# A change to a kernel

A Trainium2 kernel in raw Bass. Each change is traced through the code before it is run; then its result is given, and at the end why.

## The inputs

From the reference program:

~~~python
kernel_name = 'mk_decoder_preln_d2_seqx_r4_7da46f'
~~~

The reference program's inputs, by name, type and shape:

~~~text
x: float32 [2, 1024, 256]
ctx_1024: float32 [2, 154, 256]
mask_BxSxS2_bk1: bool [2, 1024, 154]
L0_attn_Wq: float32 [256, 512]
L0_attn_Wk: float32 [256, 1024]
L0_attn_Wv: float32 [256, 512]
L0_attn_Wb: float32 [256, 8]
L0_attn_Wa: float32 [256, 4]
L0_attn_Wg: float32 [256, 256]
L0_attn_Wo: float32 [256, 256]
L0_attn_A_log: float32 [4]
L0_attn_dt_bias: float32 [4]
L0_attn_wq_conv: float32 [512, 4]
L0_attn_wk_conv: float32 [1024, 4]
L0_attn_wv_conv: float32 [512, 4]
L0_attn_o_norm_weight: float32 [64]
L0_xattn_Wq: float32 [1024, 256]
L0_xattn_bq: float32 [1024]
L0_xattn_Wkv: float32 [2048, 256]
L0_xattn_bkv: float32 [2048]
L0_xattn_Wo: float32 [256, 1024]
L0_xattn_bo: float32 [256]
L0_ffn_Wg: float32 [256, 8]
L0_ffn_W1: float32 [8, 256, 1024]
L0_ffn_b1: float32 [8, 1024]
L0_ffn_W2: float32 [8, 1024, 256]
L0_ffn_b2: float32 [8, 256]
L1_attn_Wqkv: float32 [768, 256]
L1_attn_Wproj: float32 [256, 256]
L1_attn_bproj: float32 [256]
L1_xattn_Wq: float32 [256, 256]
L1_xattn_bq: float32 [256]
L1_xattn_Wk: float32 [256, 256]
L1_xattn_bk: float32 [256]
L1_xattn_Wv: float32 [256, 256]
L1_xattn_bv: float32 [256]
L1_xattn_Wo: float32 [256, 256]
L1_xattn_bo: float32 [256]
L1_ffn_gate_w: float32 [32, 256]
L1_ffn_gate_bias: float32 [32]
L1_ffn_expert_gate: float32 [32, 128, 256]
L1_ffn_expert_up: float32 [32, 128, 256]
L1_ffn_expert_down: float32 [32, 256, 128]
L1_ffn_shared_gate: float32 [256, 256]
L1_ffn_shared_up: float32 [256, 256]
L1_ffn_shared_down: float32 [256, 256]
~~~

## The kernel

This version passes the check below. Parts that the changes do not touch are left out, as marked.

~~~python
from contextlib import ExitStack
import numpy as np
import concourse.bass as bass
from concourse import mybir
F32 = mybir.dt.float32
F32R = mybir.dt.float32r
BF16 = mybir.dt.bfloat16
I32 = mybir.dt.int32
U8 = mybir.dt.uint8
ALU = mybir.AluOpType
ACT = mybir.ActivationFunctionType
AX = mybir.AxisListType.X
P = 128
# ... lines 14 to 40 left out
def constant_arrays():
# ... lines 42 to 46 left out
    c["ident"] = np.eye(P, dtype=f)
    c["ones"] = np.ones((P, P), f)
# ... lines 49 to 64 left out
    c["earlier"] = np.repeat(np.tril(np.ones((NG, NG), f), -1).reshape(1, NG * NG), P, 0)
# ... lines 66 to 91 left out
        self.ap, self.filled, self.emptied, self.n, self.at = ap, filled, emptied, 0, {}
# ... lines 93 to 109 left out
def program(nc, a, out, stages="ABCDEF"):
    _, at, _, _ = constant_arrays()
    with ExitStack() as ctx:
# ... lines 113 to 121 left out
        banks = [Bank(ctx.enter_context(nc.psum_tensor(f"bank{i}", [P, 512], F32))[:, :],
                      sem(f"bank{i}_filled"), sem(f"bank{i}_emptied")) for i in range(8)]
# ... lines 124 to 139 left out
        ident, ones = const("ident"), const("ones")
# ... lines 141 to 199 left out
        def plan_ln(s, bank=None):
# ... lines 201 to 250 left out
        def ln_pe(t, s):
# ... lines 252 to 256 left out
            for m in range(2):
                for c in range(KD):
                    i = t.e.transpose(b.ap[:, (c * 2 + m) * P:(c * 2 + m + 1) * P],
                                      normed_row(k, n2, m)[:, c * P:(c + 1) * P], ident)
# ... lines 261 to 302 left out
        def plan_route(s, bank=None):
# ... lines 304 to 354 left out
        def route_pe(t, s):
# ... lines 356 to 366 left out
            else:
# ... lines 368 to 371 left out
                i = t.e.matmul(all_, ones, flat(ro.before), start=False, stop=h == 0, skip_group_check=True)
                if h:
                    first = ro.upto[:, 0, :, NTH - 1]
                    t.e.matmul(all_.rearrange("p (b n) -> p b n", b=NB4), ones, bc(first, NTH),
                               start=False, stop=True, skip_group_check=True)
                    counts_ = b.ap[:, NTH * NB4:(NTH + 1) * NB4]
                    t.e.matmul(counts_, ones, first, start=True, stop=False, skip_group_check=True)
                    i = t.e.matmul(counts_, ones, ro.upto[:, 1, :, NTH - 1], start=False, stop=True, skip_group_check=True)
# ... lines 380 to 415 left out
                v.step(v.e.tensor_tensor(flat(c1), flat(c1), const("earlier").unsqueeze(1).broadcast_to([P, NTH, NG * NG]), ALU.mult)); v.settle()
# ... lines 417 to 505 left out
        def stage_a(sx):
# ... lines 507 to 768 left out
            def tensor(t):
                for s in order:
# ... lines 771 to 816 left out
                    elif what == "rows":
                        t.wait_ge(gate_dve.sem, gate_dve.at[2,])
                        free(t, *s)
                        t.e.transpose(b.ap[:, 0:P], line(G), ident).then_inc(b.filled, 1)
                    elif what == "kt":
# ... lines 822 to 824 left out
                        for h in range(H):
                            i = t.e.transpose(heads(b.ap, DK)[:, h, :], KQ[n % 2][:, cc, h, 0:B * R], ident)
                        i.then_inc(b.filled, 1)
                    elif what == "qn":
# ... lines 829 to 831 left out
                        for pr in range(2):
                            for h in range(H):
                                i = t.e.matmul(b.ap[:, pr * H + h:pr * H + h + 1], qsq[:, pr, h].rearrange("p b t -> p (b t)"), ones[:, 0:1], start=True, stop=True,
                                               skip_group_check=True)
                        i.then_inc(b.filled, 1)
                    elif what == "vt":
# ... lines 838 to 841 left out
                        for v in range(2):
                            i = t.e.transpose(b.ap[:, v * P:(v + 1) * P], Vv[n % 2][:, v, cc, :, :], ident)
# ... lines 844 to 952 left out
                    elif what == "ot":
# ... lines 954 to 956 left out
                        for j in range(KD):
                            i = t.e.transpose(b.ap[:, j * P:(j + 1) * P], flat(gt[:, p % 2])[:, j * P:(j + 1) * P], ident)
# ... lines 959 to 1289 left out
                        g_.e.tensor_tensor(e_, e_, const("after").unsqueeze(1).broadcast_to([P, CB * H, R]),
                                           ALU.add).then_inc(shifted.sem, 1)
# ... lines 1292 to 1326 left out
        def stage_b(sx):
# ... lines 1328 to 1456 left out
            def tensor(t):
                for s in order:
# ... lines 1459 to 1506 left out
                    elif what == "turn":
# ... lines 1508 to 1511 left out
                        for par in range(2):
                            for j in range(2):
                                for hf in range(2):
                                    for half, rows_ in enumerate(halves):
                                        b = at[s + (half,)]
                                        i = t.e.transpose(by_head(b.ap)[:, par, j, hf, :],
                                                          Pm[u % NPB][rows_, par, j, hf * HALF:(hf + 1) * HALF],
                                                          ident[rows_, rows_], tile_position=(rows_.start, 0))
# ... lines 1520 to 1683 left out
        def stage_c(sx):
# ... lines 1685 to 1763 left out
                    counted.mark(s[1], 0)
                    counted.mark(s[1], 1)
                elif what == "code":
                    coded.mark(*s[1:])
                    continue
                elif what == "split":
                    high_done.mark(s[1])
                    (split_done if on_pool(s[1]) else low_done).mark(s[1])
                    continue
                elif what == "pick":
                    index_ready.mark(s[1])
                elif what == "turn":
                    ex_high.mark(*s[1:])
                elif what == "up":
                    hidden.mark(*s[1:])
                elif what == "scatter":
                    continue
                elif what == "offset":
                    offset.mark(s[1])
                    continue
                elif what == "down":
                    if s[2] == FT - 1:
                        for half in range(2):
                            weighed.mark(s[1], 2 * half)
                            banks[3 + half].turn("C", "down", s[1])
                    else:
                        used.mark(*s[1:])
                    continue
                i = {"logits": 2, "flip": 6, "digit": 3, "ties": 4, "ranks": 5, "pick": 7}.get(what)
                if what == "up":
                    i = (s[1] * FT + s[2]) % 3
                elif what == "turn":
                    i = 5 + s[2] // 2
                at[s] = banks[i]
                banks[i].turn(*k)
            for c in (tied, tied, turned, listed):
                c.mark()
            x_done["C"] = [(scattered, 16 * SB * NE0)]
            filled = lambda e, *s: e.wait_ge(at[s].filled, at[s].at[("C",) + s])
            emptied = lambda e, *s: e.wait_ge(at[s].emptied, at[s].at[("C",) + s])
            free = lambda e, *s: e.wait_ge(at[s].emptied, at[s].at[("C",) + s] - 1)
            down_filled = lambda e, e_, half: e.wait_ge(banks[3 + half].filled, banks[3 + half].at["C", "down", e_])
            down_emptied = lambda e, e_, half: e.wait_ge(banks[3 + half].emptied, banks[3 + half].at["C", "down", e_])
            def fetch(y, u):
                e_, cols = u // 4, slice(u % 4 * FF // 4, (u % 4 + 1) * FF // 4)
                y.e.dma_start(w1(raw[u % NR]), a["c_w1"][e_][:, cols].rearrange("(k p) n -> p k n", p=P)).then_inc(wt_in[u % NR], 16)
                y.e.dma_start(w2(raw[u % NR]), a["c_w2"][e_][cols, :].rearrange("(f p) n -> p f n", p=P)).then_inc(wt_in[u % NR], 16)
            def down_part(e, j):
                e_, f = parts[j]
                if f == FT - 1:
                    down_filled(e, e_, 1)
                else:
                    e.wait_ge(used.sem, used.at[e_, f])
            def split(e, u):
                done = split_done if on_pool(u) else low_done
                e.wait_ge(done.sem, done.at[u,])
            last_part = lambda u: (u + 1) * FH - 1
            def sync(y):
                y.e.dma_start(wg[:, :, :], by_rows("c_wg")).then_inc(g_in, 16)
                for u in range(NR):
                    for used_, count in (values_used if u < NR // 2 else b_split):
                        y.wait_ge(used_, count)
                    fetch(y, u)
                for n2 in range(NT // 2):
                    out_emptied(y, "B", 2 * n2)
                    out_emptied(y, "B", 2 * n2 + 1)
                    y.e.dma_start(dram(summed, n2), X[:, 2 * n2:2 * n2 + 2, :]).then_inc(x_out, 16)
                    y.wait_ge(xn_ready.sem, xn_ready.at["C", n2])
                    y.e.dma_start(dram(normed, n2), xn[:, place_of("C", n2)]).then_inc(stored[place_of("C", n2)], 16)
                y.e.dma_start(b1[:, :], a["c_b1"]).then_inc(v_in, 16)
                y.e.dma_start(b2[:, :, :], a["c_b2"].unsqueeze(0).broadcast_to([P, NE0, D])).then_inc(v_in, 16)
                y.e.dma_start(wd[:, 0:KD * 3 * D].rearrange("p (k n) -> p k n", k=KD), by_rows("d_wqkv")).then_inc(weights_in["D"], 16)
                y.e.dma_start(wd[:, KD * 3 * D:KD * 4 * D].rearrange("p (k n) -> p k n", k=KD), by_rows("d_wo")).then_inc(weights_in["D"], 16)
                for u in range(NR, NU):
                    split(y, u - NR)
                    fetch(y, u)
                y.wait_ge(scattered, 16 * SB * NE0)
                for n2 in range(NT // 2):
                    y.e.dma_start(X[:, 2 * n2:2 * n2 + 2, :], dram(summed, n2)).then_inc(x_back[n2], 16)
            def three(t, out_, lhsT, rhs, first, last):
# ... lines 1844 to 1849 stand in the diff
                    if what in ("code", "split", "norm", "scatter", "offset"):
                        continue
                    if what == "ln":
                        ln_pe(t, s)
                        continue
                    if what == "down":
                        _, e_, f = s
                        w, h = [w2(wp[(e_ * FT + f) // FH % NW][:, x]) for x in range(2)], hp[(e_ * FT + f) % NH_]
                        emptied(t, "up", e_, f)
                        for m in range(SB):
                            half = banks[3 + m // 2]
                            if f == 0 and m % 2 == 0:
                                t.wait_ge(half.emptied, half.at["C", "down", e_] - 1)
                            cols = slice(m * P, (m + 1) * P)
                            i = three(t, half.ap[:, m % 2 * D:(m % 2 + 1) * D], (h[:, 0, cols], h[:, 1, cols]),
                                      [x[:, f % FH, :] for x in w], f == 0 and m % 2 == 0, f == FT - 1)
                            if f == FT - 1 and m % 2:
                                i.then_inc(half.filled, 1)
                        if f < FT - 1:
                            i.then_inc(used.sem, 1)
                        continue
                    free(t, *s)
                    if what == "logits":
                        t.wait_ge(g_in, 16)
                        for n2 in range(NT // 2):
                            ln_emptied(t, "C", n2)
                        for j in range(KD):
                            for q in range(4):
                                i = t.e.matmul(b.ap[32 * q:32 * q + 32, :], wg[:, j, :], XT[:, j, q * 4 * P:(q + 1) * 4 * P],
                                               start=j == 0, stop=j == KD - 1, tile_position=(0, 32 * q), skip_group_check=True)
                    elif what == "flip":
                        emptied(t, "logits")
                        for q in range(4):
                            i = t.e.transpose(b.ap[:, q * P:(q + 1) * P], ST[:, q * P:(q + 1) * P], ident)
                    elif what == "digit":
                        for n in range(NT):
# ... lines 1886 to 1896 stand in the diff
                        for n in range(NT):
                            t.wait_ge(coded.sem, coded.at[e_, 4 * n // NT])
# ... lines 1899 to 1904 stand in the diff
                        for j in range(2):
                            for k in range(KD):
                                i = t.e.transpose(b.ap[:, (k * 2 + j) * P:(k * 2 + j + 1) * P],
                                                  ex[e_ % 2][:, m + j, k * P:(k + 1) * P], ident)
                    elif what == "up":
                        _, e_, f = s
                        emptied(t, "turn", e_, 0)
                        emptied(t, "turn", e_, 2)
                        u = (e_ * FT + f) // FH
                        split(t, u)
                        w = [w1(wp[u % NW][:, x]) for x in range(2)]
                        cols = slice(f % FH * P, (f % FH + 1) * P)
                        for k in range(KD):
                            i = three(t, b.ap, [x[:, k, cols] for x in w], [exT[e_ % 2][:, x, k, :] for x in range(2)],
                                      k == 0, k == KD - 1)
                    i.then_inc(b.filled, 1)
            def vector(v):
                fence(v, "C")
                for s in order:
                    what, b = s[0], at.get(s)
                    if what == "norm":
                        ln_dve(v, s)
                    elif what == "logits":
                        v.step(v.e.memset(th[:, :], 0.0))
                        v.step(v.e.memset(onesb[:, :], 1.0))
                        v.step(v.e.memset(resets[:], 1.0)); v.settle()
                        v.step(v.e.memset(resets[:, :, :, 0], 0.0))
                        v.step(v.e.tensor_scalar(later[:, :], const("tri"), -1.0, None, ALU.add)); v.settle()
                    elif what == "flip":
                        filled(v, *s)
                        v.e.tensor_scalar(SN[:].rearrange("p (q c) e -> p q c e", q=4),
                                          b.ap.rearrange("p (c q e) -> p q c e", c=4, q=4)[:, :, :, 0:NE0],
                                          1.0, None, ALU.add).then_inc(b.emptied, 1)
                        emptied(v, *s)
                        v.e.reciprocal(SN[:], SN[:]).then_inc(turned.sem, 1)
                        v.wait_ge(turned.sem, 1)
                    elif what == "digit":
                        i = s[1]
                        v.step(v.e.tensor_tensor(cands[:].bitcast(I32), bc(digits[:, i, :], NE0).bitcast(I32),
                                                 th[:, :].unsqueeze(1).broadcast_to([P, NT3 + 1, NE0]).bitcast(I32),
                                                 ALU.bitwise_or)); v.settle()
                        if i:
                            filled(v, "digit", i - 1)
                        for half in range(2):
                            tiles = slice(CUT, NT) if half else slice(0, CUT)
                            nt_ = tiles.stop - tiles.start
                            v.e.tensor_tensor(ges[:, tiles], SN[:, tiles].unsqueeze(2)
                                              .broadcast_to([P, nt_, NT3, NE0]),
                                              cands[:, 1:].unsqueeze(1).broadcast_to([P, nt_, NT3, NE0]),
                                              ALU.is_ge).then_inc(counted.sem, 1)
                        v.wait_ge(counted.sem, counted.at[i, 1])
                        filled(v, *s)
                        v.e.scalar_tensor_tensor(cands[:, 1:], b.ap[:, 0:NT3 * NE0].rearrange("p (v e) -> p v e", v=NT3), float(CAP),
                                                 cands[:, 1:], ALU.is_ge, ALU.mult).then_inc(b.emptied, 1)
                        emptied(v, *s)
                        v.step(v.e.tensor_reduce(th[:, :], cands[:].rearrange("p v e -> p e v"), AX, ALU.max)); v.settle()
                    elif what == "ties":
                        v.wait_ge(turned.sem, 2)
                        for k, op in enumerate((ALU.is_gt, ALU.is_equal)):
                            v.e.tensor_tensor(marks[:, k], S[:], bc(th[:, :], NT), op).then_inc(tied.sem, 1)
                        filled(v, *s)
                        v.e.tensor_tensor_scan(both(cum), both(resets), b.ap[:, 0:2 * P], 0.0, ALU.mult, ALU.add).then_inc(b.emptied, 1)
                        emptied(v, *s)
                        v.step(v.e.tensor_scalar(room[:, :], cum[:, 0, :, NT - 1], -1.0, float(CAP), ALU.mult, ALU.add)); v.settle()
                    elif what == "ranks":
                        filled(v, *s)
                        v.e.tensor_tensor(both(cum), both(cum), b.ap[:, 0:2 * P], ALU.add).then_inc(b.emptied, 1)
                        emptied(v, *s)
                        v.wait_ge(tied.sem, tied.n)
                        v.step(v.e.tensor_tensor(least[:], cum[:, 1], bc(room[:, :], NT), ALU.min)); v.settle()
                        v.step(v.e.tensor_tensor(cum[:, 1], cum[:, 1], bc(room[:, :], NT), ALU.is_le)); v.settle()
                        v.step(v.e.tensor_tensor(marks[:, 1], marks[:, 1], cum[:, 1], ALU.mult))
                        v.step(v.e.tensor_tensor(rk_, rk_, least[:], ALU.add)); v.settle()
                        v.step(v.e.tensor_tensor(marks[:, 0], marks[:, 0], marks[:, 1], ALU.add)); v.settle()
                        v.step(v.e.tensor_tensor(rk_, rk_, marks[:, 0], ALU.mult)); v.settle()
                        v.step(v.e.tensor_scalar(rk_, rk_, -1.0 - MID, None, ALU.add)); v.settle()
                    elif what == "code":
                        _, e_, q = s
                        v.wait_ge(iota_ready, 1)
                        if e_:
# ... lines 1985 to 2113 left out
        def stage_d(sx):
# ... lines 2115 to 2208 left out
            def tensor(t):
                for s in order:
# ... lines 2211 to 2216 left out
                    if what == "turn":
# ... lines 2218 to 2220 left out
                        for r in range(2):
                            t.wait_ge(weighted.sem, weighted.at[g, 2 * h + r])
                            for j in range(2):
                                for kt in tiles(g // 2):
                                    for half, rows_ in enumerate(halves):
                                        b = at[s + (half,)]
                                        i = t.e.transpose(by_group(b.ap)[:, r, j, kt, :],
                                                          Pm[of(g, 2 * h + r)][rows_, j, kt * P:(kt + 1) * P],
                                                          ident[rows_, rows_], tile_position=(rows_.start, 0))
# ... lines 2230 to 2241 left out
                    elif what == "keys":
                        _, n, kq = s
                        t.wait_ge(rotated.sem, rotated.at[n,])
                        for m in range(NQ4):
                            i = t.e.transpose(b.ap[:, m * P:(m + 1) * P],
                                              qk[n % 2][:, kq, m * 4:(m + 1) * 4, :].rearrange("p h d -> p (h d)"), ident)
# ... lines 2248 to 2280 left out
                    elif what == "across":
                        g = s[1]
                        emptied(t, "mix", g)
                        for j in range(2):
                            i = t.e.transpose(b.ap[:, j * P:(j + 1) * P], OT[g % 2][:, j, :], ident)
                    elif what == "flip":
# ... lines 2287 to 2289 left out
                        for j in range(KD):
                            i = t.e.transpose(b.ap[:, j * P:(j + 1) * P], flat[:, j * P:(j + 1) * P], ident)
# ... lines 2292 to 2458 left out
        def stage_e(sx):
            t_ = lambda name, shape, dt=F32: sb("e_" + name, shape, dt, ctx=sx)
# ... lines 2461 to 2589 left out
            def tensor(t):
                t.wait_ge(w_in, 144)
                for s in order:
# ... lines 2593 to 2604 left out
                    if what == "turn":
# ... lines 2606 to 2608 left out
                        for r in range(2):
                            t.wait_ge(weighted.sem, weighted.at[g, 2 * h + r])
                            for j in range(2):
                                for hf in range(2):
                                    for half, rows_ in enumerate(halves):
                                        b = at[s + (half,)]
                                        i = t.e.transpose(by_group(b.ap)[:, r, j, hf, :],
                                                          Pm[of(g, 2 * h + r)][rows_, j, hf * HALF:(hf + 1) * HALF],
                                                          ident[rows_, rows_], tile_position=(rows_.start, 0))
# ... lines 2618 to 2671 left out
                    elif what == "across":
                        g = s[1]
                        emptied(t, "mix", g)
                        for j in range(2):
                            i = t.e.transpose(b.ap[:, j * P:(j + 1) * P], OT[g % 2][:, j, :], ident)
                    elif what == "flip":
# ... lines 2678 to 2680 left out
                        for j in range(KD):
                            i = t.e.transpose(b.ap[:, j * P:(j + 1) * P], flat[:, j * P:(j + 1) * P], ident)
# ... lines 2683 to 2823 left out
        def stage_f(sx):
# ... lines 2825 to 3006 left out
            def tensor(t):
                for s in order:
# ... lines 3009 to 3015 left out
                    elif what == "list":
                        free(t, *s)
                        route_emptied(t, "inverse", 1)
                        t.e.transpose(b.ap[:, 0:P], ro.whole, ident).then_inc(b.filled, 1)
                    elif what == "turn":
# ... lines 3021 to 3023 left out
                        for k in range(KD):
                            for m in range(2):
                                i = t.e.transpose(b.ap[:, (k * 2 + m) * P:(k * 2 + m + 1) * P],
                                                  ex[tile % 2][:, 2 * h + m, k * P:(k + 1) * P], ident)
# ... lines 3028 to 3060 left out
            def schedule(v, piece):
# ... lines 3062 to 3079 left out
                if piece == 0:
# ... lines 3081 to 3085 left out
                    v.step(v.e.tensor_tensor_scan(cum[:, :], ones[:, 0:NB4], full[:, :], 0.0, ALU.mult, ALU.add)); v.settle()
                elif piece == 1:
                    runs(0, NBIG, BIG, cum[:, :], None)
                elif piece == 2:
# ... lines 3090 to 3097 left out
                    v.step(v.e.tensor_tensor_scan(cum[:, :], ones[:, 0:NB4], full[:, :], 0.0, ALU.mult, ALU.add)); v.settle()
# ... lines 3099 to 3323 left out
    wide, _, masks, small = constant_arrays()
# ... lines 3325 to 3373 left out
~~~

## The check

Each version is built for the chip and then run in the instruction-level simulator with its race detector on. The run must end, and the outputs must be finite and agree with the reference within bounds. A version can fail by a data race, a semaphore race, a deadlock, NaN or inf, wrong values, a read of memory that it has not written, or a refusal by the build. The simulator fills memory that was never written with NaN and refuses most reads of bytes that still belong to an earlier tile. The race detector takes semaphore waits and drains, with what follows from them, as order. Queue order serves between TensorE's matmuls and transposes, except in the row-tile case below; on another engine it does not order a compute instruction's write after an earlier compute instruction's read, whatever the distance. It also counts as data races, when nothing orders them, two engines on one PSUM bank and 32-partition quadrant, reads included; two matmuls from different row tiles of one tiling mode into one bank and quadrant; and two Pool instructions in which different Q7 cores both read or both write the same 16 partitions, the cores being counted from each operand's start partition. A wait on an engine's compute instruction covers its earlier compute instructions. Most reads of SBUF or PSUM bytes last written under another tensor's name are refused, padding included.

## Change 1, to the kernel above

~~~diff
--- before.py
+++ after.py
@@ -1844,6 +1844,9 @@
                 for n, (x, y) in enumerate(((1, 0), (0, 1), (0, 0))):
                     i = t.e.matmul(out_, lhsT[x], rhs[y], start=first and n == 0, stop=last and n == 2, skip_group_check=True)
                 return i
+            def keep_running(t, n):
+                for _ in range(n):
+                    t.e.matmul(banks[0].ap[:, 0:P], ident, ones, start=True, stop=True, skip_group_check=True)
             def tensor(t):
                 for s in order:
                     what, b = s[0], at.get(s)
@@ -1886,11 +1889,17 @@
                             t.wait_ge(counted.sem, counted.at[s[1], int(n >= CUT)])
                             i = t.e.matmul(b.ap[:, 0:NT3 * NE0], onesb[:, :], ges[:, n].rearrange("p v e -> p (v e)"),
                                            start=n == 0, stop=n == NT - 1, skip_group_check=True)
+                        i.then_inc(b.filled, 1)
+                        keep_running(t, 5)
+                        continue
                     elif what == "ties":
                         t.wait_ge(tied.sem, tied.n)
                         i = t.e.matmul(b.ap[:, 0:2 * P], ones, both(marks), start=True, stop=True, skip_group_check=True)
                     elif what == "ranks":
                         i = t.e.matmul(b.ap[:, 0:2 * P], later[:, :], both(marks), start=True, stop=True, skip_group_check=True)
+                        i.then_inc(b.filled, 1)
+                        keep_running(t, 12)
+                        continue
                     elif what == "pick":
                         e_ = s[1]
                         t.wait_ge(listed.sem, listed.n)
@@ -1899,6 +1908,10 @@
                             for m in range(SB):
                                 i = t.e.matmul(b.ap[:, m * 5:m * 5 + 5], oh[:, n, m * P:(m + 1) * P], info[:, e_, n, :],
                                                start=n == 0 and m == 0, stop=n == NT - 1, skip_group_check=True)
+                        if e_ < 2:
+                            i.then_inc(b.filled, 1)
+                            keep_running(t, 16)
+                            continue
                     elif what == "turn":
                         _, e_, m = s
                         t.wait_ge(gathered[e_ % 2][m // 2], 16 * 2 * (e_ // 2 + 1))
~~~

### Trace

**Step 1. The diff, hunk by hunk.**
- Hunk 1 adds `keep_running(t, n)` to stage C: n matmuls into `banks[0].ap[:, 0:P]`, stationary `ident`, moving `ones`, `start=True, stop=True`, with no wait and no increment.
- Hunk 2, "digit": the increment of `b.filled` moves into the branch, 5 extra matmuls follow, then `continue`.
- Hunk 2, "ranks": the same shape, with 12 extra matmuls.
- Hunk 3, "pick": for `e_ < 2` the same shape, with 16 extra matmuls; larger `e_` falls through to the shared increment.
- No tile, semaphore or `turn` count is added. The only new destination is PSUM bank 0, columns 0 to 127, all four quadrants.

**Step 2. Are the semaphore counts still the same?** The shared tail of the loop is `i.then_inc(b.filled, 1)`. In "digit", `i` is the last matmul, n = NT - 1, and the new line increments the same `b.filled` once before `continue` skips the tail. "ranks" has one matmul and one increment. "pick" with e_ = 0 and e_ = 1 increments in the branch and continues; with e_ = 2 it skips the `if` and meets the tail. Every trip therefore gives exactly one increment, attached to the same producing matmul as before. The extra matmuls increment nothing, so no `filled` value runs ahead, and bank 0's planned `turn` numbers remain right. `e_ = s[1]` stands at the head of the "pick" branch, so the name exists there.

**Step 3. Are the new operands legal and written?** `ident, ones = const("ident"), const("ones")` are set in `program`, outside the stages. Their arrays are `np.eye(P)` and `np.ones((P, P), f)`, so both are 128 by 128. "flip" already reads `ident` on TensorE earlier in this stage, and "ties" reads `ones` there as stationary operand. Stage A feeds `ones[:, 0:1]` as a moving operand. The output is 128 columns of fp32, 512 bytes, inside one 2 KiB bank; the Trainium skill allows up to 512 fp32 columns per matmul. "digit" comes after "flip" in the data flow (`SN` comes from "flip"), so `ident` has long been loaded. The parameter `n` is local to the helper and does not disturb the loop variable.

**Step 4. Does `start=True` harm an open accumulation group?** By the Trainium skill's PSUM page, a `first_mm` matmul clears the written-bits of its whole bank over the quadrants it writes, and only of that bank. The map is `{"logits": 2, "flip": 6, "digit": 3, "ties": 4, "ranks": 5, "pick": 7}`, "turn" on 5 and 6, "down" on 3 and 4, "up" on `(s[1] * FT + s[2]) % 3`. Only "up" among these reaches bank 0. An "up" group is issued whole: its loop over k runs from `k == 0` to `k == KD - 1` with three matmuls per trip and nothing between. `keep_running` is called only at the end of other branches, so it cannot split a group on the TensorE queue. The open accumulations of "down" sit in banks 3 and 4 and are untouched.

**Step 5. Can another engine still be in bank 0 during "digit" or "ranks"?** The candidates are stage B's last readers and the layer norm of stage C.
- The banks of the norm are in lines left out. "logits" runs `for n2 in range(NT // 2): ln_emptied(t, "C", n2)` before its matmuls, so every norm bank has been evacuated, and TensorE has waited for it, before the first "digit".
- Stage B's bank 0 data flows into the residual `X`, which the norm of stage C reads for all tiles. The waits therefore put stage B's readers before the norm, and the norm before TensorE's `ln_emptied`. The exact lines of that chain in stage B are left out.

For "digit" i = 0 the five matmuls thus find bank 0 quiet. For a middle i and the last i nothing else has taken bank 0, because "up" needs the experts' gathered rows, which need "pick". "ranks" also precedes "pick", since the codes depend on the ranks. These two sites close.

**Step 6. Pick 0.** "up" of expert 0 needs `emptied(t, "turn", 0, 0)` and "turn" 0 needs `gathered[0][...]`, which follows `index_ready` of pick 0. So no "up" can precede pick 0, and its 16 matmuls write a bank nobody reads. The next user is "up" with (0·FT + 0) % 3 = 0: TensorE after TensorE, in issue order on full-array matmuls. The Trainium skill states that matmuls start and complete in program order, so "up" overwrites afterwards with `first`, and its reader waits for "up"'s own `filled`.

**Step 7. Pick 1.** Could "up" 0, 0 or 0, 3 already have been issued, with its reader still draining bank 0? `keep_running` has no wait on `banks[0].emptied`, so that order would be a conflict between TensorE's write and the reader. The order list is in lines left out. The printed code does show `ex[e_ % 2]`, `exT[e_ % 2]` and `gathered[e_ % 2]`: two experts' rows are held at once, which fits indices of experts 0 and 1 being picked before expert 0's products begin. The bound `e_ < 2` matches that depth: from pick 2 on, "up" is in use and the filler is absent. The printed lines do not prove the order, and no printed line contradicts it; this remains the open risk.

**Step 8. Do the neighbours on the queue suffer?** After a filler the next TensorE work waits on `free`, `counted` or `tied` as before, and the fillers wait on nothing, so no cycle can form. The result in bank 0 is the finite value 1 and nobody reads it. Row tiles: the fillers and "logits" both use all 128 rows, and "logits" writes bank 2, so no row-tile pair meets in one bank and quadrant.

**Step 9. Weighing.** The increments are equal in number and place, the operands are legal and loaded, and bank 0 is idle through "digit", "ranks" and pick 0. The riskiest new access is the write to bank 0 after pick 1; if an "up" of expert 0 were issued before it, the fault would be a data race on that bank. For the earlier sites the closing line is `ln_emptied(t, "C", n2)` in "logits"; for pick 1 it is the limit `e_ < 2` beside the two-deep expert buffers. The forecast is a pass, with a bank conflict as the alternative.

Verdict before the run: it passes the check (chance of passing: 75 in 100).

### Result

The version failed with a data race.

~~~text
PsumBankConflict: PSUM bank conflict (core 0): PE WRITE(bank0) and the earlier Activation WRITE(bank0) both use PSUM bank 0, partitions 0-31, and nothing orders them: the earlier instruction is Activation instruction #1511 and engine PE is only synchronized with Activation instructions through #1509.
Prior Instruction I-31729 : ACT Activation out=[dt.float32@bank0_set:[[512, 128], [1, 512]]] in=[dt.float32@bank0_set:[[512, 128], [1, 512]], dt.float32@c_b1_set:[[64, 128], [1, 1]], 1, 0] func=ActivationFunctionType.Gelu  update:S[hidden]++1
Current Instruction I-10956 :  PE Matmult out=[dt.float32@bank0_set:[[512, 128], [1, 128]]] in=[dt.float32@wide_set+128:[[1382, 128], [1, 128]], dt.float32@wide_set:[[1382, 128], [1, 128]]] start_tensor_calc=True stop_tensor_calc=True tile_size=(128, 128) tile_position=(0, 0) 
~~~

## Trying a fix

Step 7 found this fault: Activation #1511, the Gelu with `c_b1` that updates `hidden`, is the "up" user of bank 0. TensorE I-10956 is a filler, synchronized only through #1509. One repair is a bank whose reader TensorE has waited for; pick's own qualifies after `emptied(t, *s)`.

~~~diff
--- before.py
+++ after.py
@@ -1845,7 +1845,7 @@
                     i = t.e.matmul(out_, lhsT[x], rhs[y], start=first and n == 0, stop=last and n == 2, skip_group_check=True)
                 return i
-            def keep_running(t, n):
+            def keep_running(t, n, bank=banks[0]):
                 for _ in range(n):
-                    t.e.matmul(banks[0].ap[:, 0:P], ident, ones, start=True, stop=True, skip_group_check=True)
+                    t.e.matmul(bank.ap[:, 0:P], ident, ones, start=True, stop=True, skip_group_check=True)
             def tensor(t):
                 for s in order:
@@ -1911,5 +1911,6 @@
                         if e_ < 2:
                             i.then_inc(b.filled, 1)
-                            keep_running(t, 16)
+                            emptied(t, *s)
+                            keep_running(t, 16, b)
                             continue
                     elif what == "turn":
~~~

Both pick fillers now write bank 7 only after `emptied(t, *s)`, the same count on which the next pick's `free` relies, and no later tenant has been issued by then. "digit" and "ranks" keep bank 0, before any "up". The new risk is a deadlock, if the left-out reader of pick waits for later TensorE work; since readers likely follow the same `order`, this weighs little. No count or space changes. Chance of passing: 88 in 100.

The patched version passed the check.

The run confirms that the fillers behind picks 0 and 1 pass in bank 7 once `emptied(t, *s)` has been waited for; the patched version was not run on a chip. It cures the fault. It gives up the filler's overlap with pick's readout, also at pick 0, where "up" cannot yet hold bank 0. That the readers follow `order` was a guess at left-out lines; the run met no deadlock.

## Why change 1 failed

A TensorE write into a PSUM bank must be ordered, by waits or drains, after another engine's earlier accesses to the quadrants it writes; queue order on TensorE does not order ScalarE. The rule is the check's, on two engines in one bank and quadrant. Before the change each "up" met it through `free(t, *s)`.

A chip could be harmed too: the Trainium skill's PSUM page says a TensorE write against ScalarE in one bank and quadrant at the same time raises `PSUM_COLLISION`, with wrong reads and mostly dropped engine writes.

The trace in hindsight. Step 7 posed the right question and left it open, then leaned on "The bound `e_ < 2` matches that depth". Double buffers equally allow expert 1's pick to sit among expert 0's "up" steps, so they order nothing. Of the two picks, only pick 0 has a chain that puts it ahead of every "up", and the link of that chain from `index_ready` to the gather is in lines left out. That difference spoke for forecasting a data race before the run. The message does not name the call site; that the filler is the one behind pick 1 follows from this chain.

Step 9 repeats the error by naming `e_ < 2` as a closing line; a branch condition is no semaphore wait. Step 8's "nobody reads it" misses the harm at pick 1: the filler can overwrite columns 0 to 127 of a Gelu result that is still to be used. Step 4 is right about accumulation groups, but a whole group on the TensorE queue says nothing of the ScalarE reader after it.

The patched version uses a wait that the code already had: the count in `emptied(t, *s)` is the one that the next pick's `free` relies on.

To carry over. When filler matmuls are added to keep TensorE running, find for each call site the wait, or chain of waits, that puts the last ScalarE or VectorE access to the borrowed bank, in the quadrants it writes, before it; buffer depth and issue order on TensorE do not supply one.
